# A change to a kernel

A Trainium2 kernel in Tile. Each change is traced through the code before it is run; then its result is given, and at the end why.

## The inputs

From the reference program:

~~~python
kernel_name = 'mk_hybrid_d2_jaxref_r8_92e97d'
~~~

The reference program's inputs, by name, type and shape:

~~~text
L0_attn_a_x_bld: float32 [2, 1024, 128]
L0_attn_a_Wq: float32 [128, 16, 64]
L0_attn_a_Wkv_down: float32 [128, 32]
L0_attn_a_Wk_up: float32 [32, 16, 64]
L0_attn_a_Wv_up: float32 [32, 16, 64]
L0_attn_a_Wout: float32 [16, 64, 128]
L0_attn_b_norm_w: float32 [128]
L0_attn_b_skip_w: float32 [256, 128]
L0_attn_b_in_w: float32 [256, 128]
L0_attn_b_conv_w: float32 [256, 4]
L0_attn_b_conv_b: float32 [256]
L0_attn_b_wd1: float32 [64, 256]
L0_attn_b_wd2: float32 [256, 64]
L0_attn_b_wd2_b: float32 [256]
L0_attn_b_wb: float32 [16, 256]
L0_attn_b_wc: float32 [16, 256]
L0_attn_b_A_log: float32 [256, 16]
L0_attn_b_W_D: float32 [256]
L0_attn_b_out_w: float32 [128, 256]
L0_ffn_W_fc: float32 [512, 128]
L0_ffn_W_proj: float32 [128, 512]
L1_attn_a_gamma: float32 [1, 1, 128]
L1_attn_a_beta: float32 [1, 1, 128]
L1_attn_a_w_qkv: float32 [128, 384]
L1_attn_a_w_out: float32 [128, 128]
L1_attn_a_b_out: float32 [128]
L1_attn_b_w_qkv: float32 [128, 384]
L1_attn_b_b_qkv: float32 [384]
L1_attn_b_w_proj: float32 [128, 128]
L1_attn_b_b_proj: float32 [128]
L1_ffn_Wg: float32 [8, 128, 512]
L1_ffn_Wu: float32 [8, 128, 512]
L1_ffn_Wd: float32 [8, 512, 128]
~~~

## The kernel

This version passes the check below. Parts that the changes do not touch are left out, as marked.

~~~python
from contextlib import ExitStack
import numpy as np
import concourse.bass as bass
import concourse.tile as tile
from concourse import mybir
from concourse._compat import with_exitstack
from concourse.masks import make_causal_mask, make_identity
F32 = mybir.dt.float32
BF16 = mybir.dt.bfloat16
AF = mybir.ActivationFunctionType
ALU = mybir.AluOpType
AX = mybir.AxisListType
ENG = mybir.EngineType
PSUM = bass.MemoryType.PSUM
P = 128
B = 2
L = 1024
D = 128
NT = B * L // P
TPB = L // P
EPS = 1e-5
class Ctx:
    def __init__(self, ctx, tc, dram):
        nc = tc.nc
        self.nc, self.tc, self.dram = nc, tc, dram
        self.const = ctx.enter_context(tc.tile_pool(name="const", bufs=1))
        self.small = ctx.enter_context(tc.tile_pool(name="small", bufs=4))
        self.x = self.const.tile([P, NT, D], F32, name="x_res")
        self.ident = self.const.tile([P, P], F32, name="ident")
        make_identity(nc, self.ident)
        self.eps = self.const.tile([P, 1], F32, name="eps")
        nc.vector.memset(self.eps, EPS)
    def load(self, name, src, shape, eng=None, pool=None):
        t = (pool or self.const).tile(shape, F32, name=name)
        (eng or self.nc.sync).dma_start(out=t, in_=src)
        return t
def layernorm(g, src, dst, nt):
    nc = g.nc
    st = g.small.tile([P, nt, 6], F32, name="ln_st")
    mv = g.small.tile([P, nt, 2], F32, name="ln_mv")
    for t in range(nt):
        nc.vector.bn_stats(st[:, t, :], src[:, t, :])
        nc.vector.bn_aggr(mv[:, t, :], st[:, t, :])
    rs = g.small.tile([P, nt], F32, name="ln_rs")
    nc.scalar.activation(rs, mv[:, :, 1], AF.Sqrt, bias=g.eps)
    nc.vector.reciprocal(rs, rs)
    for t in range(nt):
        nc.vector.tensor_scalar(
            dst[:, t, :], src[:, t, :], mv[:, t, 0:1], rs[:, t : t + 1], ALU.subtract, ALU.mult
        )
def transpose4(g, ps, src):
    for t in range(4):
        g.nc.tensor.transpose(ps[:, t, :], src[:, t, :], g.ident)
def latent_attention(g, w):
    nc, tc = g.nc, g.tc
    C, J, LD = 4, 4, 32
    with ExitStack() as es:
        pool = lambda name, bufs, **kw: es.enter_context(tc.tile_pool(name=name, bufs=bufs, **kw))
        big = pool("a0_big", 1)
        wc = big.tile([P, 16 * LD], F32, name="a0_wc")
        wvo = big.tile([P, C, D], F32, name="a0_wvo")
        qT = big.tile([P, C, B * L], F32, name="a0_qT")
        latT = big.tile([P, B * L], F32, name="a0_latT")
        lat = big.tile([P, NT, LD], F32, name="a0_lat")
        mask = big.tile([P, P], BF16, name="a0_mask")
        identb = big.tile([P, P], BF16, name="a0_identb")
        nc.vector.tensor_copy(identb, g.ident)
        with tc.tile_pool(name="a0_mk", bufs=1) as mk:
            maskf = mk.tile([P, P], F32, name="a0_maskf")
            make_causal_mask(nc, maskf, mask_val=-3.0e38)
            nc.vector.tensor_copy(mask, maskf)
        addm = big.tile([P, C, P], BF16, name="a0_addm")
        ones = big.tile([P, C, LD], F32, name="a0_ones")
        nc.vector.memset(ones, 0.0)
        pick = big.tile([P, C, P], F32, name="a0_pick")
        nc.vector.memset(pick, 0.0)
        for c in range(C):
            nc.vector.memset(ones[:, c, c::C], 1.0)
            for j in range(J):
                q = slice(32 * j, 32 * j + 32)
                first = 32 * j + 3 * c
                hot = g.small.tile([P, 1], F32, name="a0_hot")
# ... lines 83 to 87 left out
        with tc.tile_pool(name="a0_prep", bufs=1) as prep, tc.tile_pool(name="a0_pp", bufs=6, space=PSUM) as pp:
# ... lines 89 to 91 left out
            wk4 = prep.tile([P, J, LD], F32, name="a0_wk4")
            for j in range(J):
                nc.gpsimd.tensor_copy(wk4[:, j, :], w["wkd"])
            psw = pp.tile([P, 512], F32, name="a0_ps")
# ... lines 96 to 100 left out
            psv = pp.tile([P, C, D], F32, name="a0_ps")
# ... lines 102 to 107 left out
            for n in range(4):
                cols = bass.ts(n, 512)
                u = prep.tile([P, 4, D], F32, name="a0_u", bufs=2)
                uT = prep.tile([P, 512], F32, name="a0_uT", bufs=2)
                layernorm(g, g.x[:, 4 * n : 4 * n + 4, :], u, 4)
                pt = pp.tile([P, 4, P], F32, name="a0_ps")
                transpose4(g, pt, u)
                nc.vector.tensor_copy(uT, pt.rearrange("p a b -> p (a b)"))
                pl = pp.tile([P, 512], F32, name="a0_ps")
                nc.tensor.matmul(pl, wk4.rearrange("p a b -> p (a b)"), uT, start=True, stop=True)
                nc.scalar.copy(latT[:, cols], pl)
                plt = pp.tile([P, 4, LD], F32, name="a0_ps")
# ... lines 120 to 124 left out
                for c in range(C):
                    pq = pp.tile([P, 512], F32, name="a0_ps")
# ... lines 127 to 131 left out
        seq = pool("a0_seq", 1)
        work = pool("a0_work", 2)
        def row_maxima(b, ps):
            nm = seq.tile([P, 2, TPB, C * J], F32, name="a0_nm")
            for i in range(TPB):
                q = bass.ds(b * L + i * P, P)
                nk = (i + 1) * P
                for c in range(C):
                    for half, n0 in enumerate(range(0, nk, 512)):
                        n = min(nk - n0, 512)
                        s = ps.tile([P, J, 512], F32, name="a0_s")
# ... lines 143 to 160 left out
            terms = seq.tile([P, TPB, P], BF16, name="a0_terms")
            nc.gpsimd.memset(terms, 0.0)
            rest = nm[:, 0].rearrange("p i (c j) -> p i j c", c=C)
            for t in range(3):
                part = terms.rearrange("p i (j r) -> p i j r", j=J)[:, :, :, t : 3 * C : 3]
                nc.vector.tensor_copy(part, rest)
                if t < 2:
                    left = seq.tile([P, TPB, J, C], F32, name=f"a0_left{t}")
                    nc.vector.tensor_sub(left, rest, part)
                    rest = left
            pt = ps.tile([P, TPB, P], BF16, name="a0_mt")
            for i in range(TPB):
                nc.tensor.transpose(pt[:, i, :], terms[:, i, :], identb)
            nmT = seq.tile([P, L], BF16, name="a0_nmT", bufs=2)
            nc.vector.tensor_copy(nmT, pt.rearrange("p a b -> p (a b)"))
            return nmT
        def attend(b, nmT, ps, ps_o):
            for half in range(2):
                kbs = list(range(4 * half + 4))
                dT = ps_o.tile([P, 512], F32, name="a0_dT")
                oU = work.tile([P, C, 512], F32, name="a0_oU")
                oTs = {}
                def exponentials(c, kb):
                    off = max(kb * P - half * 512, 0)
                    q0 = b * L + half * 512 + off
                    n = 512 - off
                    ss = [ps.tile([P, 2, 512], F32, name="a0_st") for _ in range(2)]
                    for j in range(J):
                        quad = slice(32 * j, 32 * j + 32)
                        nc.tensor.matmul(
                            ss[j // 2][:, j % 2, off:],
                            latT[quad, b * L + kb * P : b * L + kb * P + P],
                            qT[quad, c, q0 : q0 + n],
                            start=True,
                            stop=False,
                        )
                    for j in range(J):
                        quad = slice(32 * j, 32 * j + 32)
                        nc.tensor.matmul(
                            ss[j // 2][:, j % 2, off:],
                            addm[quad, c, :],
                            nmT[quad, half * 512 + off : half * 512 + 512],
                            start=False,
                            stop=True,
                        )
                    pTs = []
                    for s in ss:
                        pT = work.tile([P, 2, 512], F32, name="a0_pT", bufs=6)
                        nc.scalar.activation(pT[:, :, off:], s[:, :, off:], AF.Exp)
                        if kb * P >= half * 512:
                            diag = pT[:, :, off : off + P]
                            nc.gpsimd.affine_select(
                                out=diag,
                                in_=diag,
                                pattern=[[0, 2], [1, P]],
                                compare_op=ALU.is_ge,
                                fill=0.0,
                                base=0,
                                channel_multiplier=-1,
                            )
                        pTs.append(pT)
                    return pTs, off
                def weigh(c, kb, pTs, off):
                    if kb == 0:
                        oTs[c] = ps_o.tile([P, 512], F32, name="a0_oT")
                    for j in range(J):
                        nc.tensor.matmul(
                            oTs[c][32 * j : 32 * j + 32, off:],
                            lat[:, b * TPB + kb, :],
                            pTs[j // 2][:, j % 2, off:],
                            start=(kb == 0),
                            stop=(kb == kbs[-1]),
                        )
                    for j in range(J):
                        nc.tensor.matmul(
                            dT[32 * j : 32 * j + 32, off:],
                            ones[:, c, :],
                            pTs[j // 2][:, j % 2, off:],
                            start=(c == 0 and kb == 0),
                            stop=(c == C - 1 and kb == kbs[-1]),
                        )
                    if kb == kbs[-1]:
                        nc.vector.tensor_copy(oU[:, c, :], oTs.pop(c))
# ... lines 244 to 250 left out
                rec = work.tile([P, 512], F32, name="a0_rec")
                nc.vector.reciprocal(rec, dT)
                oT = work.tile([P, C, 512], F32, name="a0_on")
                for c in range(C):
                    rr = ps.tile([P, 2, 512], F32, name="a0_st")
                    nc.tensor.matmul(rr[:, 0, :], pick[:, c, :], rec, start=True, stop=True)
                    nc.vector.tensor_mul(oT[:, c, :], oU[:, c, :], rr[:, 0, :])
                for i in range(4):
                    pf = ps.tile([P, 2, 512], F32, name="a0_st")
# ... lines 260 to 266 left out
        with tc.tile_pool(name="a0_ps_a", bufs=2, space=PSUM) as ps:
            for b in range(B):
                nmTs.append(row_maxima(b, _Tagged(ps, "a0_s")))
        with (
            tc.tile_pool(name="a0_ps_b", bufs=3, space=PSUM) as ps,
            tc.tile_pool(name="a0_ps_o", bufs=1, space=PSUM) as ps_o,
# ... lines 273 to 275 left out
class _Tagged:
    def __init__(self, pool, tag):
        self.pool, self.tag = pool, tag
    def tile(self, *args, **kw):
        return self.pool.tile(*args, tag=self.tag, **kw)
def _spikes(y):
    beta, one = np.float32(0.9), np.float32(1.0)
    mem, count = np.float32(0.0), 0
    for _ in range(5):
        reset = one if mem - one > 0 else np.float32(0.0)
        mem = beta * mem + y - reset * one
        count += int(mem - one > 0)
    return count
def _fires_from(count):
    low, high = (int(np.float32(v).view(np.int32)) for v in (0.0, 2.0))
    while high - low > 1:
        mid = (low + high) // 2
        if _spikes(np.int32(mid).view(np.float32)) >= count:
            high = mid
        else:
            low = mid
    return float(np.int32(high).view(np.float32))
SPIKES_AT = [_fires_from(count) for count in range(1, 6)]
def spiking_ffn(g, w):
    nc, tc = g.nc, g.tc
    FC = 4
    with ExitStack() as es:
        pool = lambda name, bufs, **kw: es.enter_context(tc.tile_pool(name=name, bufs=bufs, **kw))
        work = pool("f0_work", 2)
# ... lines 305 to 307 left out
        for n in range(4):
            xs = g.x[:, 4 * n : 4 * n + 4, :]
            u = work.tile([P, 4, D], F32, name="f0_u")
            layernorm(g, xs, u, 4)
            pt = ps_t.tile([P, 4, P], F32, name="f0_pt")
            transpose4(g, pt, u)
            uT = work.tile([P, 512], F32, name="f0_uT")
            nc.scalar.copy(uT, pt.rearrange("p a b -> p (a b)"))
            hT = work.tile([P, FC, 512], F32, name="f0_hT")
            for fc in range(FC):
                ph = ps_h.tile([P, 512], F32, name="f0_ph")
                nc.tensor.matmul(ph, w["wfcT"][:, bass.ts(fc, P)], uT, start=True, stop=True)
                r = work.tile([P, 512], F32, name="f0_r")
                nc.scalar.activation(r, ph, AF.Relu)
                nc.gpsimd.tensor_mul(hT[:, fc, :], r, r)
            py = ps_y.tile([P, 4, D], F32, name="f0_py")
# ... lines 324 to 328 left out
            cnt = work.tile([P, 512], F32, name="f0_cnt")
            yv = py.rearrange("p a b -> p (a b)")
            nc.vector.tensor_scalar(cnt, yv, SPIKES_AT[0], None, ALU.is_ge)
            for level in SPIKES_AT[1:]:
                c2 = work.tile([P, 512], F32, name="f0_cnt")
# ... lines 334 to 337 left out
def state_space(g, w):
    nc, tc = g.nc, g.tc
    EB, R, S, N, CH = 2, 4, 4, 16, 512
    with ExitStack() as es:
        pool = lambda name, bufs, **kw: es.enter_context(tc.tile_pool(name=name, bufs=bufs, **kw))
        one = pool("s_one", 1)
        seq = pool("s_seq", 1)
        work = pool("s_work", 2)
        ps = pool("s_ps", 8, space=PSUM)
        def bank(name):
            return ps.tile([P, CH], F32, name=name, tag="s_bank")
        negA = one.tile([P, EB * R * S], F32, name="s_negA")
        nc.scalar.activation(negA, w["A_logT"], AF.Exp)
        nc.vector.tensor_scalar(negA, negA, -1.0, None, ALU.mult)
        pick = one.tile([P, S, N, 8], F32, name="s_pick")
        fold = one.tile([P, S, 32], F32, name="s_fold")
        nc.vector.memset(fold, 0.0)
        byrow = one.tile([P, 8], F32, name="s_byrow")
# ... lines 356 to 364 left out
        inw = one.tile([P, 4, 2 * P], F32, name="s_inw")
        nc.gpsimd.tensor_mul(inw, w["conv_row"], w["in_wT"].unsqueeze(1).to_broadcast([P, 4, 2 * P]))
        def project(lhs, rows=P):
            pm = bank("s_pm")
            for k, (a, r) in enumerate(lhs):
                nc.tensor.matmul(pm[:rows], a, r, start=(k == 0), stop=(k == len(lhs) - 1))
            return pm[:rows]
        chunks = [(n, bass.ts(n, CH)) for n in range(2)]
        for b in range(B):
            tiles = slice(b * TPB, (b + 1) * TPB)
            xb = g.x[:, tiles, :]
            u = seq.tile([P, TPB, D], F32, name="s_u")
            st = g.small.tile([P, TPB, 6], F32, name="ln_st")
            mv = g.small.tile([P, TPB, 2], F32, name="ln_mv")
# ... lines 379 to 381 left out
            rs = g.small.tile([P, TPB], F32, name="ln_rs")
            nc.scalar.activation(rs, mv[:, :, 1], AF.Sqrt, bias=g.eps)
            nc.vector.reciprocal(rs, rs)
            rr = g.small.tile([P, TPB], F32, name="s_rr")
# ... lines 386 to 389 left out
            un = seq.tile([P, TPB, D], F32, name="s_un", tag="s_l0")
# ... lines 391 to 395 left out
            xnT = seq.tile([P, L + 3], F32, name="s_xnT", tag="s_l1")
# ... lines 397 to 405 left out
            gate = seq.tile([P, EB, L], F32, name="s_gate")
            xc = seq.tile([P, EB, L], F32, name="s_xc")
# ... lines 408 to 415 left out
            rT = seq.tile([64, L], F32, name="s_rT")
            Bx = seq.tile([P, L], F32, name="s_Bx")
            Cx = seq.tile([P, L], F32, name="s_Cx")
# ... lines 419 to 423 left out
            delta = seq.tile([P, EB, L], F32, name="s_delta")
            dtx = seq.tile([P, EB, L], F32, name="s_dtx")
            for e in range(EB):
                z = work.tile([P, L], F32, name="s_z", bufs=1)
                v = work.tile([P, L], F32, name="s_v", bufs=1)
# ... lines 429 to 433 left out
                ln = work.tile([P, L], F32, name="s_ln", bufs=1)
                nc.scalar.activation(ln, v, AF.Ln, bias=1.0)
                rnd = work.tile([P, L], F32, name="s_rnd", bufs=1)
# ... lines 437 to 442 left out
            yg = seq.tile([P, EB, L], F32, name="s_yg", tag="s_l0")
            states = {}
            def repeat(e, s, n, r):
                cols = bass.ts(n, CH)
                pd, px = [bank("s_pd") for _ in range(2)], [bank("s_px") for _ in range(2)]
                for outs, src, row in ((pd, delta, r), (px, dtx, (r + 2) % R)):
                    for k in range(2):
                        q = slice(32 * (row + k), 32 * (row + k) + 32)
                        nc.tensor.matmul(
                            outs[k], pick[q, s].rearrange("p n i -> p (n i)"), src[q, e, cols], start=True, stop=True
                        )
                decays = []
                for k in range(2):
                    a = work.tile([P, CH], F32, name="s_a", bufs=4)
                    tile_ = (e * R + r + k) * S + s
                    nc.scalar.activation(a, pd[k], AF.Exp, scale=negA[:, tile_ : tile_ + 1])
                    decays.append(a)
                return decays, px
            def recur(e, s, n, r, a, px):
                cols = bass.ts(n, CH)
                nc.vector.tensor_mul(px, px, Bx[:, cols])
                h = work.tile([P, CH], F32, name="s_h", bufs=8)
                first = states.pop((s, r))[:, CH - 1 : CH] if n else 0.0
                nc.vector.tensor_tensor_scan(h, a, px, first, ALU.mult, ALU.add)
                states[s, r] = h
                hc = work.tile([P, CH], F32, name="s_hc", bufs=8)
                nc.gpsimd.tensor_mul(hc, h, Cx[:, cols])
                return hc
            def sums(e, s, n, hcs, py):
                for r in range(R):
                    nc.tensor.matmul(
                        py[n][32 * r : 32 * r + 32, :], fold[:, s, :], hcs[r], start=(s == 0), stop=(s == S - 1)
                    )
                if s == S - 1:
                    cols = bass.ts(n, CH)
                    nc.vector.scalar_tensor_tensor(
                        yg[:, e, cols], xc[:, e, cols], w["W_D"][:, e, :], py[n], ALU.mult, ALU.add
                    )
                    nc.gpsimd.tensor_mul(yg[:, e, cols], yg[:, e, cols], gate[:, e, cols])
            groups = [(e, s, n) for e in range(EB) for s in range(S) for n in range(2)]
            pairs = [(*gr, r) for gr in groups for r in (0, 2)]
            pys, hcs = {}, {}
            with tc.manual_schedule(engines={ENG.PE}):
                ahead = repeat(*pairs[0])
                for p, (e, s, n, r) in enumerate(pairs):
                    decays, px = ahead
                    if p + 1 < len(pairs):
                        ahead = repeat(*pairs[p + 1])
                    if r == 2 and p > 1:
                        pe, ps_, pn = groups[p // 2 - 1]
                        if ps_ == 0:
                            pys.setdefault(pe, {})[pn] = bank("s_py")
                        sums(pe, ps_, pn, hcs.pop(p // 2 - 1), pys[pe])
                    for k in range(2):
                        hcs.setdefault(p // 2, []).append(recur(e, s, n, r + k, decays[k], px[k]))
                sums(*groups[-1], hcs.pop(len(groups) - 1), pys[EB - 1])
            for n, cols in chunks:
                po = bank("s_po").rearrange("p (a b) -> p a b", a=4)
                for t in range(4):
                    for e in range(EB):
                        nc.tensor.matmul(
                            po[:, t, :],
                            yg[:, e, bass.ts(4 * n + t, P)],
                            w["out_wT"][:, e, :],
                            start=(e == 0),
                            stop=(e == EB - 1),
                        )
                xn = g.x[:, b * TPB + 4 * n : b * TPB + 4 * n + 4, :]
                nc.vector.tensor_add(xn, xn, po)
def linear_attention(g, w):
    nc, tc = g.nc, g.tc
    H, HD = 4, 32
    with ExitStack() as es:
        pool = lambda name, bufs, **kw: es.enter_context(tc.tile_pool(name=name, bufs=bufs, **kw))
        seq = pool("l_seq", 2)
        ps_m = pool("l_ps_m", 3, space=PSUM)
        ps_c = pool("l_ps_c", 1, space=PSUM)
        for b in range(B):
            tiles = slice(b * TPB, (b + 1) * TPB)
            u = seq.tile([P, TPB, D], F32, name="l_u")
            layernorm(g, g.x[:, tiles, :], u, TPB)
            un = seq.tile([P, TPB, D], F32, name="l_un")
            layernorm(g, u, un, TPB)
            pt = ps_m.tile([P, TPB, P], F32, name="l_pm")
            for t in range(TPB):
                nc.tensor.transpose(pt[:, t, :], un[:, t, :], g.ident)
            xnT = seq.tile([P, L], F32, name="l_xnT")
            nc.vector.tensor_scalar(
                xnT, pt.rearrange("p a b -> p (a b)"), w["gamma"], w["beta"], ALU.mult, ALU.add
            )
            def project(cols):
                pm = ps_m.tile([P, L], F32, name="l_pm")
                for n0 in range(0, L, 512):
                    nc.tensor.matmul(
                        pm[:, n0 : n0 + 512], w["w_qkv1"][:, cols], xnT[:, n0 : n0 + 512], start=True, stop=True
                    )
                return pm
            pk = project(slice(P, 2 * P))
            nmax = g.small.tile([P, 1], F32, name="l_nmax")
            nc.vector.tensor_reduce(nmax, pk, AX.X, ALU.max, negate=True)
            kT = seq.tile([P, L], F32, name="l_kT")
            den = g.small.tile([P, 1], F32, name="l_den")
            nc.scalar.activation(kT, pk, AF.Exp, bias=nmax, accum_out=den)
            rec = g.small.tile([P, 1], F32, name="l_rec")
            nc.vector.reciprocal(rec, den)
            pq = project(slice(0, P))
            qT = seq.tile([P, L], F32, name="l_qT")
            nc.scalar.mul(qT, pq, HD**-0.5)
            pv = ps_m.tile([P, TPB, P], F32, name="l_pm")
            for t in range(TPB):
                nc.tensor.matmul(
                    pv[:, t, :], xnT[:, bass.ts(t, P)], w["w_qkv1"][:, 2 * P : 3 * P], start=True, stop=True
                )
            v = seq.tile([P, TPB, P], F32, name="l_v")
            nc.scalar.copy(v, pv)
            pkt = ps_m.tile([P, TPB, P], F32, name="l_pm")
            for t in range(TPB):
                nc.tensor.transpose(pkt[:, t, :], kT[:, bass.ts(t, P)], g.ident)
            k = seq.tile([P, TPB, P], F32, name="l_k")
            nc.vector.tensor_copy(k, pkt)
            pc = ps_c.tile([P, P], F32, name="l_pc")
            for t in range(TPB):
                nc.tensor.matmul(pc, k[:, t, :], v[:, t, :], start=(t == 0), stop=(t == TPB - 1))
            ctx = seq.tile([P, P], F32, name="l_ctx")
            nc.gpsimd.memset(ctx, 0.0)
            for h in range(H):
                q = slice(HD * h, HD * h + HD)
                nc.vector.tensor_scalar(ctx[q, q], pc[q, q], rec[q, :], None, ALU.mult)
            pa = ps_m.tile([P, L], F32, name="l_pm")
            for n0 in range(0, L, 512):
                nc.tensor.matmul(pa[:, n0 : n0 + 512], ctx, qT[:, n0 : n0 + 512], start=True, stop=True)
            aT = seq.tile([P, L], F32, name="l_aT")
            nc.scalar.copy(aT, pa)
            po = ps_m.tile([P, TPB, D], F32, name="l_pm")
            for t in range(TPB):
                nc.tensor.matmul(po[:, t, :], aT[:, bass.ts(t, P)], w["w_out1"], start=True, stop=True)
            nc.gpsimd.tensor_add(u, u, w["b_out1"].unsqueeze(1).to_broadcast([P, TPB, D]))
            nc.vector.tensor_add(u, u, po)
            nc.gpsimd.tensor_add(g.x[:, tiles, :], g.x[:, tiles, :], u)
def experts_ffn(g, w):
    nc, tc = g.nc, g.tc
    NE, FC = 8, 4
    with ExitStack() as es:
        pool = lambda name, bufs, **kw: es.enter_context(tc.tile_pool(name=name, bufs=bufs, **kw))
        work = pool("e_work", 3)
        ps_g = pool("e_ps_g", 2, space=PSUM)
        ps_u = pool("e_ps_u", 2, space=PSUM)
        ps_o = pool("e_ps_o", 2, space=PSUM)
        ps_t = pool("e_ps_t", 2, space=PSUM)
        for n in range(4):
            xs = g.x[:, 4 * n : 4 * n + 4, :]
            u = work.tile([P, 4, D], F32, name="e_u")
            layernorm(g, xs, u, 4)
            pt = ps_t.tile([P, 4, P], F32, name="e_pt")
            transpose4(g, pt, u)
            uT = work.tile([P, 512], F32, name="e_uT")
            nc.vector.tensor_copy(uT, pt.rearrange("p a b -> p (a b)"))
            po = ps_o.tile([P, 512], F32, name="e_po")
            for e in range(NE):
                for fc in range(FC):
                    f = bass.ts(fc, P)
                    pg = ps_g.tile([P, 512], F32, name="e_pg")
                    nc.tensor.matmul(pg, w["Wg"][:, e, f], uT, start=True, stop=True)
                    pu = ps_u.tile([P, 512], F32, name="e_pu")
                    nc.tensor.matmul(pu, w["Wu"][:, e, f], uT, start=True, stop=True)
                    sg = work.tile([P, 512], F32, name="e_sg")
                    nc.scalar.activation(sg, pg, AF.Silu)
                    h = work.tile([P, 512], F32, name="e_h")
                    nc.vector.tensor_mul(h, sg, pu)
                    nc.tensor.matmul(
                        po,
                        w["Wd"][:, e, fc, :],
                        h,
                        start=(e == 0 and fc == 0),
                        stop=(e == NE - 1 and fc == FC - 1),
                    )
            oT = work.tile([P, 512], F32, name="e_oT")
            nc.scalar.copy(oT, po)
            pt = ps_t.tile([P, 4, P], F32, name="e_pt")
            transpose4(g, pt, oT.rearrange("p (a b) -> p a b", a=4))
            nc.vector.tensor_add(xs, xs, pt)
def head_softmax_attention(g, w):
    nc, tc = g.nc, g.tc
    J, K, HD, H = 4, 4, 8, 16
    scale = HD**-0.5
    with ExitStack() as es:
        pool = lambda name, bufs, **kw: es.enter_context(tc.tile_pool(name=name, bufs=bufs, **kw))
        one = pool("h_one", 1)
        seq = pool("h_seq", 1)
        work = pool("h_work", 2)
        ps_s = pool("h_ps_s", 1, space=PSUM)
        ps_d = pool("h_ps_d", 2, space=PSUM)
        ps_o = pool("h_ps_o", 2, space=PSUM)
        keep = one.tile([P, K], F32, name="h_keep")
        for k in range(K):
            nc.vector.tensor_reduce(
                keep[:, k : k + 1],
                g.ident.rearrange("p (j k d) -> p k j d", j=J, k=K)[:, k],
                AX.XY,
                ALU.add,
            )
        for b in range(B):
            tiles = slice(b * TPB, (b + 1) * TPB)
            u = seq.tile([P, TPB, D], F32, name="h_u")
            layernorm(g, g.x[:, tiles, :], u, TPB)
            uT = seq.tile([P, L], F32, name="h_uT")
            pt = ps_s.tile([P, J, 512], F32, name="h_s")
            for t in range(TPB):
                nc.tensor.transpose(pt[:, t // 4, bass.ts(t % 4, P)], u[:, t, :], g.ident)
            nc.scalar.copy(uT, pt[:, 0:2, :].rearrange("p a b -> p (a b)"))
            pm = ps_s.tile([P, J, 512], F32, name="h_s")
            for which in range(2):
                for n in range(2):
                    nc.tensor.matmul(
                        pm[:, 2 * which + n, :],
                        w["w_qkv2"][:, bass.ts(which, P)],
                        uT[:, bass.ts(n, 512)],
                        start=True,
                        stop=True,
                    )
            qz = seq.tile([P, K, L], F32, name="h_qz")
            for k in range(K):
                nc.vector.tensor_scalar(
                    qz[:, k, :],
                    pm[:, 0:2, :].rearrange("p a b -> p (a b)"),
                    w["b_qk2"][:, 0:1],
                    keep[:, k : k + 1],
                    ALU.add,
                    ALU.mult,
                )
            kT = seq.tile([P, L], F32, name="h_kT")
            nc.vector.tensor_scalar(
                kT, pm[:, 2:4, :].rearrange("p a b -> p (a b)"), w["b_qk2"][:, 1:2], None, ALU.add
            )
            pv = ps_s.tile([P, J, 512], F32, name="h_s")
            for t in range(TPB):
                nc.tensor.matmul(
                    pv[:, t // 4, bass.ts(t % 4, P)],
                    uT[:, bass.ts(t, P)],
                    w["w_qkv2"][:, 2 * P : 3 * P],
                    start=True,
                    stop=True,
                )
            vz = seq.tile([P, TPB, J, K, K * HD], F32, name="h_vz")
            nc.gpsimd.memset(vz, 0.0)
            v5 = pv[:, 0:2, :].rearrange("p a (t j k d) -> p (a t) j k d", t=4, j=J, k=K)
            b5 = w["b_v2"].rearrange("p (j k d) -> p j k d", j=J, k=K)
            for k in range(K):
                for t in range(TPB):
                    nc.vector.tensor_tensor(
                        vz[:, t, :, k, k * HD : (k + 1) * HD], v5[:, t, :, k, :], b5[:, :, k, :], ALU.add
                    )
            def products(qb, kb):
                s = ps_s.tile([P, J, 512], F32, name="h_s")
                for j in range(J):
                    quad = slice(32 * j, 32 * j + 32)
                    nc.tensor.matmul(
                        s[:, j, :].rearrange("p (k q) -> p k q", k=K),
                        kT[quad, bass.ts(kb, P)],
                        qz[quad, :, bass.ts(qb, P)],
                        start=True,
                        stop=True,
                    )
                return s
            def exponentials(s):
                heads = s.rearrange("p j (k q) -> p (j k) q", k=K)
                m = work.tile([P, P], F32, name="h_m")
                nc.vector.tensor_reduce(m, heads.rearrange("p h q -> p q h"), AX.X, ALU.max)
                e = work.tile([P, H, P], F32, name="h_e", bufs=4)
                nc.vector.tensor_sub(e, heads, m.unsqueeze(1).to_broadcast([P, H, P]))
                for half in range(2):
                    eh = e[:, 8 * half : 8 * half + 8, :]
                    nc.scalar.activation(eh, eh, AF.Exp, scale=scale)
                return e
            def pairs(e):
                e2 = work.tile([P, 4, P], F32, name="h_e2")
                nc.gpsimd.tensor_add(e2, e[:, 0:4, :], e[:, 4:8, :])
                return e2
            def denominators(e, e2):
                pd = ps_d.tile([P, P], F32, name="h_pd")
                terms = [e[:, h, :] for h in range(8, H)] + [e2[:, h, :] for h in range(4)]
                for k, term in enumerate(terms):
                    nc.tensor.matmul(pd, g.ident, term, start=(k == 0), stop=(k == len(terms) - 1))
                return pd
            def inverse(pd):
                r = work.tile([P, P], F32, name="h_r")
                nc.vector.reciprocal(r, pd)
                return r
            def normalize(e, r):
                a = work.tile([P, H, P], F32, name="h_a", bufs=3)
                nc.gpsimd.tensor_mul(a, e, r.unsqueeze(1).to_broadcast([P, H, P]))
                return a
            def weigh(qb, kb, a, po):
                for k in range(K):
                    for j in range(J):
                        nc.tensor.matmul(
                            po[32 * j : 32 * j + 32, :],
                            vz[:, kb, j, k, :],
                            a[:, 4 * j + k, :],
                            start=(kb == 0 and k == 0),
                            stop=(kb == TPB - 1 and k == K - 1),
                        )
            def finish(qb, po):
                oT = work.tile([P, P], F32, name="h_oT")
                nc.scalar.copy(oT, po)
                pf = ps_d.tile([P, D], F32, name="h_pd")
                nc.tensor.matmul(pf, oT, w["w_proj2"], start=True, stop=True)
                o = work.tile([P, D], F32, name="h_y")
                nc.vector.tensor_add(o, w["b_proj2"], pf)
                xt = g.x[:, b * TPB + qb, :]
                nc.gpsimd.tensor_add(xt, xt, o)
            blocks = [(qb, kb) for qb in range(TPB) for kb in range(TPB)]
            n = len(blocks)
            e_, d_, a_ = {}, {}, {}
            done = None
            with tc.manual_schedule(engines={ENG.PE, ENG.DVE, ENG.Pool}):
                for i in range(-1, n + 2):
                    if i + 1 < n:
                        s = products(*blocks[i + 1])
                    r = inverse(d_.pop(i - 1)) if 0 <= i - 1 < n else None
                    if i + 1 < n:
                        e_[i + 1] = exponentials(s)
                    if 0 <= i < n:
                        d_[i] = denominators(e_[i], pairs(e_[i]))
                    if r is not None:
                        a_[i - 1] = normalize(e_.pop(i - 1), r)
                    if done is not None:
                        finish(*done)
                        done = None
                    if 0 <= i - 2 < n:
                        qb, kb = blocks[i - 2]
                        if kb == 0:
                            po = ps_o.tile([P, P], F32, name="h_po")
                        weigh(qb, kb, a_.pop(i - 2), po)
                        if kb == TPB - 1:
                            done = (qb, po)
                if done is not None:
                    finish(*done)
PHASES = [
# ... lines 782 to 786 left out
    experts_ffn,
    head_softmax_attention,
    experts_ffn,
]
@with_exitstack
def kernel_body(ctx: ExitStack, tc: tile.TileContext, d: dict, out: bass.AP, phases=PHASES):
    g = Ctx(ctx, tc, d)
    nc = tc.nc
    xd = d["x"].rearrange("(n p) c -> p n c", p=P)
    for n in range(4):
        nc.sync.dma_start(out=g.x[:, 4 * n : 4 * n + 4, :], in_=xd[:, 4 * n : 4 * n + 4, :])
    w = {}
    w["wfcT"] = g.load("wfcT", d["wfcT"], [P, 512])
    w["wprojT"] = g.load("wprojT", d["wprojT"].rearrange("(c p) o -> p c o", p=P), [P, 4, D])
    for name in ("norm_w", "skip_wT", "in_wT", "wd2T", "gamma", "beta", "w_qkv1", "w_out1", "w_qkv2", "w_proj2"):
        w[name] = g.load(name, d[name], list(d[name].shape))
    for name in ("conv_b", "wd1T", "wd2_b", "wb8T", "wc8T", "W_D", "out_wT"):
        n = d[name].shape[1]
        w[name] = g.load(name, d[name].rearrange("(e p) c -> p e c", p=P), [P, 2, n])
    w["A_logT"] = g.load("A_logT", d["A_logT"], [P, 32])
    w["conv_row"] = g.load("conv_row", d["conv_row"].partition_broadcast(P), [P, 4, 2 * P])
    w["b_qk2"] = g.load("b_qk2", d["b_qk2"], [P, 2])
    for name in ("b_out1", "b_v2", "b_proj2"):
        w[name] = g.load(name, d[name].partition_broadcast(P), [P, D])
    for name in ("Wg", "Wu"):
        w[name] = g.const.tile([P, 8, 512], F32, name=name)
    w["Wd"] = g.const.tile([P, 8, 4, D], F32, name="Wd")
    for e in range(8):
        for name in ("Wg", "Wu"):
            nc.sync.dma_start(out=w[name][:, e, :], in_=d[name][e])
        nc.sync.dma_start(out=w["Wd"][:, e], in_=d["Wd"][e].rearrange("(c p) o -> p c o", p=P))
    for phase in phases:
        phase(g, w)
    od = out.rearrange("(n p) c -> p n c", p=P)
    for n in range(4):
        nc.sync.dma_start(out=od[:, 4 * n : 4 * n + 4, :], in_=g.x[:, 4 * n : 4 * n + 4, :])
def layouts(inputs):
    import numpy as np
    a = {k: np.asarray(v) for k, v in inputs.items()}
    A, S, F = "L0_attn_a_", "L0_attn_b_", "L0_ffn_"
    Q, M, E = "L1_attn_a_", "L1_attn_b_", "L1_ffn_"
    col = lambda v: v.reshape(-1, 1)
    d = {
        "x": a[A + "x_bld"].reshape(B * L, D),
# ... lines 831 to 855 left out
        "w_qkv2": a[M + "w_qkv"],
        "b_qk2": a[M + "b_qkv"][: 2 * D].reshape(2, D).T,
        "b_v2": a[M + "b_qkv"][2 * D :],
        "w_proj2": a[M + "w_proj"],
        "b_proj2": a[M + "b_proj"],
        "Wg": a[E + "Wg"],
        "Wu": a[E + "Wu"],
        "Wd": a[E + "Wd"],
    }
    return {k: np.ascontiguousarray(v) for k, v in d.items()}
def kernel(**inputs):
    import concourse.bacc as _bacc
# ... lines 868 to 870 left out
    for name, a in layouts(inputs).items():
        arrays[f"in_{name}_dram"] = a
        args[name] = nc.dram_tensor(f"in_{name}_dram", a.shape, mybir.dt.from_np(a.dtype), kind="ExternalInput").ap()
    out = nc.dram_tensor("out_0_dram", (B * L, D), F32, kind="ExternalOutput").ap()
    with tile.TileContext(nc, schedule_with_timeline_sim=True) as tc:
        kernel_body(tc, args, out)
    r = _run(nc, [arrays], core_ids=[0])
    return r.results[0]["out_0_dram"].reshape(B, L, D)
~~~

## The check

Each version is built for the chip and then run in the instruction-level simulator with its race detector on. The run must end, and the outputs must be finite and agree with the reference within bounds. A version can fail by a data race, a semaphore race, a deadlock, NaN or inf, wrong values, a read of memory that it has not written, or a refusal by the build. The simulator fills memory that was never written with NaN and refuses most reads of bytes that still belong to an earlier tile. Tile gives a tile its slot at its first write; tiles of one tag take their slots in the order in which the code first writes them, while other ready work may be reordered; a deadlock over slots is found when the kernel is built. The race detector takes semaphore waits and drains, with what follows from them, as order. Queue order serves between TensorE's matmuls and transposes, except in the row-tile case below; on another engine it does not order a compute instruction's write after an earlier compute instruction's read, whatever the distance. It also counts as data races, when nothing orders them, two engines on one PSUM bank and 32-partition quadrant, reads included; two matmuls from different row tiles of one tiling mode into one bank and quadrant; and two Pool instructions in which different Q7 cores both read or both write the same 16 partitions, the cores being counted from each operand's start partition. A wait on an engine's compute instruction covers its earlier compute instructions. Most reads of SBUF or PSUM bytes last written under another tensor's name are refused, padding included.

## Change 1, to the kernel above

~~~diff
--- before.py
+++ after.py
@@ -579,7 +579,7 @@
             nc.gpsimd.tensor_add(u, u, w["b_out1"].unsqueeze(1).to_broadcast([P, TPB, D]))
             nc.vector.tensor_add(u, u, po)
             nc.gpsimd.tensor_add(g.x[:, tiles, :], g.x[:, tiles, :], u)
-def experts_ffn(g, w):
+def experts_ffn(g, w, chunks):
     nc, tc = g.nc, g.tc
     NE, FC = 8, 4
     with ExitStack() as es:
@@ -589,7 +589,7 @@
         ps_u = pool("e_ps_u", 2, space=PSUM)
         ps_o = pool("e_ps_o", 2, space=PSUM)
         ps_t = pool("e_ps_t", 2, space=PSUM)
-        for n in range(4):
+        for n in chunks:
             xs = g.x[:, 4 * n : 4 * n + 4, :]
             u = work.tile([P, 4, D], F32, name="e_u")
             layernorm(g, xs, u, 4)
@@ -621,7 +621,69 @@
             pt = ps_t.tile([P, 4, P], F32, name="e_pt")
             transpose4(g, pt, oT.rearrange("p (a b) -> p a b", a=4))
             nc.vector.tensor_add(xs, xs, pt)
-def head_softmax_attention(g, w):
+class ExpertStream:
+    NE, FC, NB = 8, 4, 2
+    def __init__(self, g, w, work, ps):
+        self.g, self.w, self.work, self.ps = g, w, work, ps
+        self.units, self.fresh, self.gated, self.ready = [], [], [], []
+        self.uT = {}
+    def begin(self, chunk):
+        g, nc = self.g, self.g.nc
+        u = self.work.tile([P, 2, D], F32, name="e_u")
+        layernorm(g, g.x[:, 2 * chunk : 2 * chunk + 2, :], u, 2)
+        pt = self.ps.tile([P, 2, P], F32, name="e_pgu")
+        for t in range(2):
+            nc.tensor.transpose(pt[:, t, :], u[:, t, :], g.ident)
+        self.uT[chunk] = self.work.tile([P, 2 * P], F32, name="e_uT")
+        nc.scalar.copy(self.uT[chunk], pt.rearrange("p a b -> p (a b)"))
+        self.units += [(chunk, e, fc) for e in range(self.NE) for fc in range(self.FC)]
+    def products(self):
+        nc, w = self.g.nc, self.w
+        for _ in range(2):
+            if self.units:
+                chunk, e, fc = self.units.pop(0)
+                f = bass.ts(fc, P)
+                pgu = self.ps.tile([P, 2, 2 * P], F32, name="e_pgu")
+                for k, name in enumerate(("Wg", "Wu")):
+                    nc.tensor.matmul(pgu[:, k, :], w[name][:, e, f], self.uT[chunk], start=True, stop=True)
+                self.fresh.append((chunk, e, fc, pgu))
+    def gates(self):
+        nc = self.g.nc
+        for chunk, e, fc, pgu in self.fresh:
+            sg = self.work.tile([P, 2 * P], F32, name="e_sg", bufs=4)
+            nc.scalar.activation(sg, pgu[:, 0, :], AF.Silu)
+            self.gated.append((chunk, e, fc, pgu, sg))
+        self.fresh = []
+    def multiply(self):
+        nc = self.g.nc
+        for chunk, e, fc, pgu, sg in self.gated:
+            h = self.work.tile([P, 2 * P], F32, name="e_h", bufs=8)
+            nc.vector.tensor_mul(h, sg, pgu[:, 1, :])
+            self.ready.append((chunk, e, fc, h))
+        self.gated = []
+    def outputs(self):
+        g, nc = self.g, self.g.nc
+        if len(self.ready) < 4:
+            return
+        four, self.ready = self.ready[:4], self.ready[4:]
+        chunk = four[0][0]
+        po = self.ps.tile([P, 2, D], F32, name="e_pgu")
+        for t in range(2):
+            for k, (_, e, fc, h) in enumerate(four):
+                nc.tensor.matmul(
+                    po[:, t, :], h[:, bass.ts(t, P)], self.w["Wd"][:, e, fc, :], start=(k == 0), stop=(k == 3)
+                )
+        xt = g.x[:, 2 * chunk : 2 * chunk + 2, :]
+        nc.vector.tensor_add(xt, xt, po)
+    def slot(self):
+        self.outputs()
+        self.products()
+        self.gates()
+        self.multiply()
+    def drain(self):
+        while self.units or self.fresh or self.gated or self.ready:
+            self.slot()
+def heads_and_experts(g, w):
     nc, tc = g.nc, g.tc
     J, K, HD, H = 4, 4, 8, 16
     scale = HD**-0.5
@@ -630,9 +692,11 @@
         one = pool("h_one", 1)
         seq = pool("h_seq", 1)
         work = pool("h_work", 2)
+        ework = pool("e_work", 2)
         ps_s = pool("h_ps_s", 1, space=PSUM)
-        ps_d = pool("h_ps_d", 2, space=PSUM)
-        ps_o = pool("h_ps_o", 2, space=PSUM)
+        ps_d = pool("h_ps_d", 1, space=PSUM)
+        ps_o = pool("h_ps_o", 1, space=PSUM)
+        ps_e = pool("e_ps", 2, space=PSUM)
         keep = one.tile([P, K], F32, name="h_keep")
         for k in range(K):
             nc.vector.tensor_reduce(
@@ -641,15 +705,22 @@
                 AX.XY,
                 ALU.add,
             )
-        for b in range(B):
+        ex = ExpertStream(g, w, ework, ps_e)
+        qz = seq.tile([P, K, L], F32, name="h_qz")
+        kT = seq.tile([P, L], F32, name="h_kT")
+        vz = seq.tile([P, TPB, J, K, K * HD], F32, name="h_vz")
+        nc.gpsimd.memset(vz, 0.0)
+        def prepare(b):
             tiles = slice(b * TPB, (b + 1) * TPB)
             u = seq.tile([P, TPB, D], F32, name="h_u")
             layernorm(g, g.x[:, tiles, :], u, TPB)
+            yield
             uT = seq.tile([P, L], F32, name="h_uT")
             pt = ps_s.tile([P, J, 512], F32, name="h_s")
             for t in range(TPB):
                 nc.tensor.transpose(pt[:, t // 4, bass.ts(t % 4, P)], u[:, t, :], g.ident)
             nc.scalar.copy(uT, pt[:, 0:2, :].rearrange("p a b -> p (a b)"))
+            yield
             pm = ps_s.tile([P, J, 512], F32, name="h_s")
             for which in range(2):
                 for n in range(2):
@@ -660,7 +731,7 @@
                         start=True,
                         stop=True,
                     )
-            qz = seq.tile([P, K, L], F32, name="h_qz")
+            yield
             for k in range(K):
                 nc.vector.tensor_scalar(
                     qz[:, k, :],
@@ -670,10 +741,10 @@
                     ALU.add,
                     ALU.mult,
                 )
-            kT = seq.tile([P, L], F32, name="h_kT")
-            nc.vector.tensor_scalar(
-                kT, pm[:, 2:4, :].rearrange("p a b -> p (a b)"), w["b_qk2"][:, 1:2], None, ALU.add
+            nc.scalar.activation(
+                kT, pm[:, 2:4, :].rearrange("p a b -> p (a b)"), AF.Identity, bias=w["b_qk2"][:, 1:2]
             )
+            yield
             pv = ps_s.tile([P, J, 512], F32, name="h_s")
             for t in range(TPB):
                 nc.tensor.matmul(
@@ -683,8 +754,7 @@
                     start=True,
                     stop=True,
                 )
-            vz = seq.tile([P, TPB, J, K, K * HD], F32, name="h_vz")
-            nc.gpsimd.memset(vz, 0.0)
+            yield
             v5 = pv[:, 0:2, :].rearrange("p a (t j k d) -> p (a t) j k d", t=4, j=J, k=K)
             b5 = w["b_v2"].rearrange("p (j k d) -> p j k d", j=J, k=K)
             for k in range(K):
@@ -692,101 +762,120 @@
                     nc.vector.tensor_tensor(
                         vz[:, t, :, k, k * HD : (k + 1) * HD], v5[:, t, :, k, :], b5[:, :, k, :], ALU.add
                     )
-            def products(qb, kb):
-                s = ps_s.tile([P, J, 512], F32, name="h_s")
+            yield
+        def products(qb, kb):
+            s = ps_s.tile([P, J, 512], F32, name="h_s")
+            for j in range(J):
+                quad = slice(32 * j, 32 * j + 32)
+                nc.tensor.matmul(
+                    s[:, j, :].rearrange("p (k q) -> p k q", k=K),
+                    kT[quad, bass.ts(kb, P)],
+                    qz[quad, :, bass.ts(qb, P)],
+                    start=True,
+                    stop=True,
+                )
+            return s.rearrange("p j (k q) -> p (j k) q", k=K)
+        def differences(heads):
+            m = work.tile([P, P], F32, name="h_m")
+            nc.vector.tensor_reduce(m, heads.rearrange("p h q -> p q h"), AX.X, ALU.max)
+            e = work.tile([P, H, P], F32, name="h_e", bufs=3)
+            nc.vector.tensor_sub(e, heads, m.unsqueeze(1).to_broadcast([P, H, P]))
+            return e
+        def exponentials(e):
+            for half in range(2):
+                eh = e[:, 8 * half : 8 * half + 8, :]
+                nc.scalar.activation(eh, eh, AF.Exp, scale=scale)
+        def pairs(e):
+            e2 = work.tile([P, 8, P], F32, name="h_e2")
+            for half in range(2):
+                h0 = 8 * half
+                nc.gpsimd.tensor_add(e2[:, 4 * half : 4 * half + 4, :], e[:, h0 : h0 + 4, :], e[:, h0 + 4 : h0 + 8, :])
+            return e2
+        def denominators(e2):
+            pd = ps_d.tile([P, P], F32, name="h_pd")
+            for k in range(8):
+                nc.tensor.matmul(pd, g.ident, e2[:, k, :], start=(k == 0), stop=(k == 7))
+            return pd
+        def inverse(pd):
+            r = work.tile([P, P], F32, name="h_r")
+            nc.vector.reciprocal(r, pd)
+            return r
+        def normalize(e, r):
+            a = work.tile([P, H, P], F32, name="h_a")
+            nc.gpsimd.tensor_mul(a, e, r.unsqueeze(1).to_broadcast([P, H, P]))
+            return a
+        def weigh(kb, a, po):
+            for k in range(K):
                 for j in range(J):
-                    quad = slice(32 * j, 32 * j + 32)
                     nc.tensor.matmul(
-                        s[:, j, :].rearrange("p (k q) -> p k q", k=K),
-                        kT[quad, bass.ts(kb, P)],
-                        qz[quad, :, bass.ts(qb, P)],
-                        start=True,
-                        stop=True,
+                        po[32 * j : 32 * j + 32, :],
+                        vz[:, kb, j, k, :],
+                        a[:, 4 * j + k, :],
+                        start=(kb == 0 and k == 0),
+                        stop=(kb == TPB - 1 and k == K - 1),
                     )
-                return s
-            def exponentials(s):
-                heads = s.rearrange("p j (k q) -> p (j k) q", k=K)
-                m = work.tile([P, P], F32, name="h_m")
-                nc.vector.tensor_reduce(m, heads.rearrange("p h q -> p q h"), AX.X, ALU.max)
-                e = work.tile([P, H, P], F32, name="h_e", bufs=4)
-                nc.vector.tensor_sub(e, heads, m.unsqueeze(1).to_broadcast([P, H, P]))
-                for half in range(2):
-                    eh = e[:, 8 * half : 8 * half + 8, :]
-                    nc.scalar.activation(eh, eh, AF.Exp, scale=scale)
-                return e
-            def pairs(e):
-                e2 = work.tile([P, 4, P], F32, name="h_e2")
-                nc.gpsimd.tensor_add(e2, e[:, 0:4, :], e[:, 4:8, :])
-                return e2
-            def denominators(e, e2):
-                pd = ps_d.tile([P, P], F32, name="h_pd")
-                terms = [e[:, h, :] for h in range(8, H)] + [e2[:, h, :] for h in range(4)]
-                for k, term in enumerate(terms):
-                    nc.tensor.matmul(pd, g.ident, term, start=(k == 0), stop=(k == len(terms) - 1))
-                return pd
-            def inverse(pd):
-                r = work.tile([P, P], F32, name="h_r")
-                nc.vector.reciprocal(r, pd)
-                return r
-            def normalize(e, r):
-                a = work.tile([P, H, P], F32, name="h_a", bufs=3)
-                nc.gpsimd.tensor_mul(a, e, r.unsqueeze(1).to_broadcast([P, H, P]))
-                return a
-            def weigh(qb, kb, a, po):
-                for k in range(K):
-                    for j in range(J):
-                        nc.tensor.matmul(
-                            po[32 * j : 32 * j + 32, :],
-                            vz[:, kb, j, k, :],
-                            a[:, 4 * j + k, :],
-                            start=(kb == 0 and k == 0),
-                            stop=(kb == TPB - 1 and k == K - 1),
-                        )
-            def finish(qb, po):
-                oT = work.tile([P, P], F32, name="h_oT")
-                nc.scalar.copy(oT, po)
-                pf = ps_d.tile([P, D], F32, name="h_pd")
-                nc.tensor.matmul(pf, oT, w["w_proj2"], start=True, stop=True)
-                o = work.tile([P, D], F32, name="h_y")
-                nc.vector.tensor_add(o, w["b_proj2"], pf)
-                xt = g.x[:, b * TPB + qb, :]
-                nc.gpsimd.tensor_add(xt, xt, o)
-            blocks = [(qb, kb) for qb in range(TPB) for kb in range(TPB)]
-            n = len(blocks)
-            e_, d_, a_ = {}, {}, {}
-            done = None
-            with tc.manual_schedule(engines={ENG.PE, ENG.DVE, ENG.Pool}):
+        def finish(b, qb, oT):
+            pf = ps_e.tile([P, D], F32, name="e_pgu")
+            nc.tensor.matmul(pf, oT, w["w_proj2"], start=True, stop=True)
+            o = work.tile([P, D], F32, name="h_y")
+            nc.vector.tensor_add(o, w["b_proj2"], pf)
+            xt = g.x[:, b * TPB + qb, :]
+            nc.vector.tensor_add(xt, xt, o)
+        blocks = [(qb, kb) for qb in range(TPB) for kb in range(TPB)]
+        n = len(blocks)
+        with tc.manual_schedule(engines={ENG.PE, ENG.DVE, ENG.Pool, ENG.Activation}):
+            for b in range(B):
+                other = [4, 5, 6, 7] if b == 0 else [0, 1, 2, 3]
+                ex.begin(other.pop(0))
+                for _ in prepare(b):
+                    ex.slot()
+                e_, d_, a_ = {}, {}, {}
+                done = po = None
                 for i in range(-1, n + 2):
                     if i + 1 < n:
-                        s = products(*blocks[i + 1])
+                        heads = products(*blocks[i + 1])
+                    if len(ex.units) <= 4 and other:
+                        ex.begin(other.pop(0))
+                    ex.products()
                     r = inverse(d_.pop(i - 1)) if 0 <= i - 1 < n else None
+                    ex.multiply()
                     if i + 1 < n:
-                        e_[i + 1] = exponentials(s)
-                    if 0 <= i < n:
-                        d_[i] = denominators(e_[i], pairs(e_[i]))
+                        e_[i + 1] = differences(heads)
+                    e2 = pairs(e_[i]) if 0 <= i < n else None
+                    if done is not None:
+                        oT = work.tile([P, P], F32, name="h_oT")
+                        nc.scalar.copy(oT, po)
+                    ex.gates()
+                    if i + 1 < n:
+                        exponentials(e_[i + 1])
+                    ex.outputs()
+                    if e2 is not None:
+                        d_[i] = denominators(e2)
                     if r is not None:
                         a_[i - 1] = normalize(e_.pop(i - 1), r)
                     if done is not None:
-                        finish(*done)
+                        finish(b, done, oT)
                         done = None
                     if 0 <= i - 2 < n:
                         qb, kb = blocks[i - 2]
                         if kb == 0:
                             po = ps_o.tile([P, P], F32, name="h_po")
-                        weigh(qb, kb, a_.pop(i - 2), po)
+                        weigh(kb, a_.pop(i - 2), po)
                         if kb == TPB - 1:
-                            done = (qb, po)
-                if done is not None:
-                    finish(*done)
+                            done = qb
+                oT = work.tile([P, P], F32, name="h_oT")
+                nc.scalar.copy(oT, po)
+                finish(b, done, oT)
+                ex.drain()
 PHASES = [
     latent_attention,
     spiking_ffn,
     state_space,
     spiking_ffn,
     linear_attention,
-    experts_ffn,
-    head_softmax_attention,
-    experts_ffn,
+    lambda g, w: experts_ffn(g, w, [0, 1]),
+    heads_and_experts,
+    lambda g, w: experts_ffn(g, w, [2, 3]),
 ]
 @with_exitstack
 def kernel_body(ctx: ExitStack, tc: tile.TileContext, d: dict, out: bass.AP, phases=PHASES):
~~~

### Trace

1. Inventory, in diff order.
 - `experts_ffn` takes `chunks`.
 - `ExpertStream` is new. PSUM tag `e_pgu` serves `pt`, `pgu`, `po` and, in `finish`, `pf`. SBUF tags are `e_u`, `e_uT`, `e_sg` (4) and `e_h` (8).
 - Pools: `h_ps_d` and `h_ps_o` go from 2 to 1, and `e_ps` is new with 2.
 - `qz`, `kT`, `vz` and the memset of `vz` are hoisted out of the batch loop.
 - `prepare` becomes a generator. `kT` is now produced by a ScalarE `AF.Identity`.
 - `exponentials` is split in two, `pairs` makes 8 sums, `h_e` goes from 4 to 3 and `h_a` from 3 to 2.
 - The main loop interleaves `ex.*` calls, and `manual_schedule` now also names `ENG.Activation`.
 - `PHASES` splits the experts into chunks [0, 1] and [2, 3].

2. PSUM space. `h_s` is [P, 4, 512] F32, 8 KiB, 4 banks, 1 buffer. `h_pd` takes 1 bank and `h_po` 1 bank. `pgu` is [P, 2, 256] F32 = 2048 bytes, exactly one bank, so `e_pgu` takes 2 banks. The sum is 8 of 8. Does each Python variable get its own tag instead? In the passing code `a0_ps` with `bufs=6` serves `psw`, `psv`, `pt`, `pl`, `plt` and `pq`; separate tags could not fit in 8 banks. The name is therefore the tag, and `pt`, `pgu`, `po` and `pf` share two slots.

3. SBUF space. `e_work` adds 2 + 2 + 4 + 8 = 16 KiB. `h_e` gives back 8 KiB, `h_a` gives back 8 KiB, and `h_e2` grows from 2×2 to 2×4 KiB. Net growth is about 4 KiB; the full total involves left-out lines.

4. Operand legality. `kT` on ScalarE reads PSUM and a [P, 1] SBUF bias and writes SBUF, which is legal. `tensor_mul(h, sg, pgu[:, 1, :])` has one PSUM input on VectorE. `pairs` and `normalize` on Pool touch SBUF only. Each matmul output stays inside one bank. The `po` groups for t = 0 and t = 1 run one after the other, so the second `start` clears bits only after the first sum is complete.

5. Values of the expert stream. The second experts phase covers tokens of tiles 0..15 as pieces of two tiles: `other` for b = 0 is 4..7, tiles 8..15, which is batch 1. Those are expert updates to batch 1 before its head attention, and for b = 1 pieces 0..3 update batch 0 afterwards. The first expert phase `[0, 1]` handles tiles 0..7 before batch 0's attention, and the last `[2, 3]` handles tiles 8..15 after batch 1's attention. Each batch thus gets experts, attention, experts. For one chunk, 32 units make 8 groups of 4, so no group straddles chunks. The arithmetic is consistent.

6. Head-side slots in the loop. Could one `h_s` buffer stall? `products(i+1)` needs `differences` of block i, issued on VectorE in the previous trip, so that closes. `h_pd`: `denominators` of i needs `inverse` of i−1, earlier in the same trip. `h_e` with 3: at trip i, e[i+1] takes the slot of e[i−2], whose `normalize` was in trip i−1. `h_a` with 2: a[i−1] takes the slot of a[i−3], weighed in trip i−1. `h_po`: the next `po` is first written by `weigh`, after `nc.scalar.copy(oT, po)` of that same trip. All of these point backwards.

7. `e_pgu` during `prepare`. There are 6 yields, so 6 calls of `slot()`: outputs, products, gates, multiply. In each, the two `pgu` tiles are read by `multiply` before the next slot's `po`. Counting `ready`: slot 1 ends at 2, slot 2 at 4, slot 3 pops 4 and ends at 2, slot 4 at 4, slot 5 pops and ends at 2, slot 6 ends at 4. `fresh` and `gated` are then empty, and 12 of the 32 units are used. Nothing waits forward here.

8. `e_pgu` in the main loop, where the order is different: `products`, `multiply`, `gates`, `outputs`. Trip i = −1, b = 0:
 - 20 units remain, so no `begin`. `ex.products()` writes two tiles, A and B, and both slots of the tag are taken.
 - `ex.multiply()` walks `self.gated`, which is empty, so A and B are not read by it.
 - `ex.gates()` reads `pgu[:, 0, :]` of A and B and moves them to `gated`. Their last read, `nc.vector.tensor_mul(h, sg, pgu[:, 1, :])`, is left for trip 0.
 - `ex.outputs()` finds `len(self.ready)` = 4, so it goes on: `po = self.ps.tile([P, 2, D], F32, name="e_pgu")`, a third tile of a two-slot tag, then `nc.vector.tensor_add(xt, xt, po)`.

9. Question: can `po` get a slot? The first matmul into `po` needs A released. A's release depends on the multiply of trip 0, a VectorE instruction. `manual_schedule` names `ENG.DVE`, so VectorE keeps code order: trip −1's `tensor_add(xt, xt, po)` comes before trip 0's `multiply`. The add waits for the `po` matmuls, those wait for A's slot, and A's slot waits for a multiply that stands behind the add. This is a closed cycle of TensorE slot wait and VectorE order.

10. Does some escape exist? Giving `po` its slot before A is excluded, since tiles of one tag are first written in code order and A and B are written earlier. Freeing B instead of A does not help, as B's multiply is in the same later call. Moving the multiply ahead of the add is what the manual order on VectorE forbids. The condition `len(self.ready) < 4` does not skip the call either, by the count in step 7. The same pattern returns in later trips whenever `ready` reaches 4 with fresh units.

11. Remaining place: `finish` takes `pf` from `e_pgu` too, with A and B of that trip pending while `o` on VectorE precedes the next trip's multiply, so it has the same shape of cycle when units are in flight. `begin` in the loop is milder: its `pt` waits for the previous pair's multiply, and its own VectorE layernorm does not depend on `pt`.

12. Weighing. The slots, the values and the operands of the head side hold. The cycle over `e_pgu` is met at trip −1 of the first batch, on every schedule that respects the manual VectorE order, and it is found when the kernel is built, ahead of any run. The forecast is a deadlock over slots; the one reservation is that the reading rests on `manual_schedule` holding VectorE to code order.

Verdict before the run: it deadlocks (chance of passing: 4 in 100).

### Result

The version deadlocked.

~~~text
DeadlockException: Deadlock detected!
Tile e_pgu_7651 (needed by I-7652, InstMatmult from kernel.py::673) is waiting for a slot of tag 'e_pgu' (without tag= or offset=, a tile's tag is its name) of pool 'e_ps' (bufs=2); all of that tag's slots are held by e_pgu_7635, e_pgu_7638.
If the tiles on a line above must be live at the same time, raise bufs= for their tag or give some of them another tag.
  line 964, in kernel: with tile.TileContext(nc, schedule_with_timeline_sim=True) as tc:
~~~

## Trying a fix

Steps 8 and 9 found this: `e_pgu_7651`, needed by I-7652, is `po`, and `e_pgu_7635` and `e_pgu_7638` are A and B under `bufs=2`. Moving `ex.multiply()` behind `ex.gates()` frees both before `outputs` and before step 11's `pf`, needing no ninth bank.

~~~diff
--- before.py
+++ after.py
@@ -839,5 +839,4 @@
                     ex.products()
                     r = inverse(d_.pop(i - 1)) if 0 <= i - 1 < n else None
-                    ex.multiply()
                     if i + 1 < n:
                         e_[i + 1] = differences(heads)
@@ -847,4 +846,5 @@
                         nc.scalar.copy(oT, po)
                     ex.gates()
+                    ex.multiply()
                     if i + 1 < n:
                         exponentials(e_[i + 1])
~~~

Every `e_pgu` slot is now released by an instruction that stands earlier in code: both `tensor_mul` calls precede `po`, `pf` and the next `pt`. The `e_h` count peaks at 6 of 8, and groups still hold four units of one chunk. PSUM stays at 8 banks. The remaining risk is a fault the deadlock hid, such as a race in the hoisted tiles; the printed lines show none. Chance of passing: 88 in 100.

The patched version passed the check.

The build finished and the check passed, as forecast; neither the SBUF total nor the hoisted tiles caused a fault. The patched version was not run on a chip. The patch gives up the one-trip distance between `ex.gates()` and `ex.multiply()`, so VectorE now waits for the same trip's Silu.

## Why change 1 failed

A slot that a tile waits for must be freed by a last use that does not stand, on an engine held to code order, behind an instruction that needs the waiting tile, itself or through others. The slot rule is in the message; the engine order follows from `manual_schedule` naming `ENG.DVE`. Before the change, `po` of the experts had its own pool `ps_o`, and `pf` shared the two `h_pd` buffers with `pd`.

On a chip. The build stops while the instructions are being ordered, so no program exists and nothing reaches a chip.

The trace in hindsight. The forecast was right, by the real cause. Steps 8 and 9 decided it, resting on the count in step 7 (ready 2, 4, 2, 4, 2, 4; 20 units left), which recounts correctly.

Step 12's reservation about `manual_schedule` is met by results that fit it: with only the place of `ex.multiply()` changed, the patched version builds and passes. Step 2's reading that the name is the tag is confirmed by the message. Step 3's total rested on left-out lines; the patched version, which changes no tile, was built.

Step 11's second cycle through `pf` was never seen by itself, since the build stopped at `po` first. The patched version does not have it, as the multiply now comes before `finish` in each trip.

To carry over. When several kinds of tile share a tag under `manual_schedule`, list for each first write the last use that frees its slot, and check that this use does not stand, on an engine held to code order, behind an instruction that waits, itself or through others, for the new tile. Do this for the first trip, with the list lengths left by the prologue, and for each later trip in which other tiles of the tag are written, as `pf` is here.
